# A change to a kernel

A Trainium2 kernel in Tile. Each change is traced through the code before it is run; then its result is given, and at the end why.

## The inputs

From the reference program:

~~~python
kernel_name = 'mk_hybrid_d1_jaxref_r4_5c9068'
~~~

The reference program's inputs, by name, type and shape:

~~~text
L0_attn_a_x: float32 [4, 1024, 256]
L0_attn_a_ln_gamma: float32 [256]
L0_attn_a_ln_beta: float32 [256]
L0_attn_a_w_qkv: float32 [256, 768]
L0_attn_a_b_qkv: float32 [768]
L0_attn_a_w_out: float32 [256, 256]
L0_attn_a_b_out: float32 [256]
L0_attn_b_Wk: float32 [64, 256]
L0_attn_b_Wv: float32 [64, 256]
L0_attn_b_Wq: float32 [64, 256]
L0_attn_b_Wo: float32 [256, 64]
L0_attn_b_ckw: float32 [64, 4]
L0_attn_b_ckb: float32 [64]
L0_attn_b_cvw: float32 [64, 4]
L0_attn_b_cvb: float32 [64]
L0_attn_b_cqw: float32 [64, 4]
L0_attn_b_cqb: float32 [64]
L0_attn_b_mW1: float32 [64, 64]
L0_attn_b_mW2: float32 [64, 64]
L0_attn_b_aW: float32 [64, 256]
L0_attn_b_ab: float32 [64]
L0_attn_b_eW: float32 [64, 256]
L0_attn_b_eb: float32 [64]
L0_attn_b_tW: float32 [64, 256]
L0_attn_b_tb: float32 [64]
L0_attn_b_norm_g: float32 [256]
L0_attn_b_gW: float32 [256, 256]
L0_attn_b_gb: float32 [256]
L0_ffn_weight: float32 [256, 256]
~~~

## The kernel

This version passes the check below. Parts that the changes do not touch are left out, as marked.

~~~python
from collections import deque
from contextlib import ExitStack
import concourse.bass as bass
import concourse.tile as tile
from concourse import mybir
from concourse.masks import make_identity
from concourse._compat import with_exitstack
F32 = mybir.dt.float32
AF = mybir.ActivationFunctionType
ALU = mybir.AluOpType
AX = mybir.AxisListType
PSUM = bass.MemoryType.PSUM
DRAM = bass.MemoryType.DRAM
P = 128
B, S, C = 4, 1024, 256
NT = S // P
H, HD = 16, 16
SL = 32
NG = H // 4
KR = HD + 1
VW = 8 * KR + SL - KR
D = 64
# ... lines 23 to 44 stand in the diff
    drp = ctx.enter_context(tc.tile_pool(name="drp", bufs=2, space=DRAM))
    ident = keep.tile([P, P], F32, name="ident")
    make_identity(nc, ident)
    nhalf = keep.tile([P, 8], F32, name="nhalf")
    G.memset(nhalf, -0.5)
    X = keep.tile([P, B, NT, C], F32, name="X")
    ffn = keep.tile([P, 2, C], F32, name="ffn")
    wo = keep.tile([P, 2, C], F32, name="wo")
    dq = [drk.tile([C, S], F32, name=f"dq{b}") for b in range(B)]
    dk = [drk.tile([C, S], F32, name=f"dk{b}") for b in range(B)]
    dv = [drk.tile([2, P, NT, VW], F32, name=f"dv{b}") for b in range(B)]
    dh = [drk.tile([P, 2, B, P], F32, name=f"dh{c}") for c in range(NT)]
    dzer = drk.tile([NG, N5], F32, name="dzer")
# ... lines 58 to 82 left out
    cst = ctx.enter_context(tc.tile_pool(name="cst2", bufs=1))
# ... lines 84 to 87 left out
    woT = cst.tile([D, C], F32, name="woT")
    gwT = cst.tile([P, 2, C], F32, name="gwT")
    gb_bc = cst.tile([P, C], F32, name="gb_bc")
# ... lines 91 to 101 left out
    thn = cst.tile([P, NT, B], F32, name="thn")
    fe = cst.tile([P, B, P], F32, name="fe")
    x1 = cst.tile([P, B, P], F32, name="x1")
    stp = ctx.enter_context(tc.tile_pool(name="stp", bufs=2))
    xsp = ctx.enter_context(tc.tile_pool(name="xsp", bufs=1))
# ... lines 107 to 109 left out
        w2 = stp.tile([D, B, D], F32, tag="w2", name=f"w2_{c}")
        return s1, s2, w2
    state = new_state(0)
    slp = ctx.enter_context(tc.tile_pool(name="slp", bufs=1))
    vp = ctx.enter_context(tc.tile_pool(name="vp", bufs=2))
# ... lines 115 to 124 stand in the diff
    def extra(t):
        return t.rearrange("(i r) n -> i r n", r=SL)[:, HD, :]
    units = [
        (k, b, tuple(range(g, g + N5 // w)))
        for k, (t0, w) in enumerate(BLOCKS)
        for b in range(B)
        for g in range(0, NG, N5 // w)
    ]
    U = len(units)
# ... lines 134 to 138 left out
    def load_keys(u, groups):
        if u >= U:
            return
        k, b, gs = units[u]
        for e in groups:
# ... lines 144 to 146 left out
            for i in range(4):
                h = 4 * gs[e] + i
                nc.sync.dma_start(kt[SL * i : SL * i + HD, :], dk[b][HD * h : HD * h + HD, :])
    def load_queries(u):
        if u >= U or u in qS:
# ... lines 152 to 156 left out
        for e, g in enumerate(gs):
            for i in range(4):
                h = 4 * g + i
                nc.sync.dma_start(
                    q[SL * i : SL * i + HD, e * w : (e + 1) * w], dq[b][HD * h : HD * h + HD, t0 : t0 + w]
                )
    def load_values(u):
        k, b, gs = units[u]
        if (k, b, gs[0] // 2) not in vals:
            v = vals[k, b, gs[0] // 2] = vp.tile([P, NT, VW], F32, tag="v", name=f"v_{u}")
            nc.sync.dma_start(v, dv[b][gs[0] // 2])
    nms = {}
    def maxima(u, n, pr):
        k, b, gs = units[u]
        j, hf = n // 2, n % 2
# ... lines 172 to 178 stand in the diff
                ps[:, e, :], lhsT=qS[u][o : o + SL, j * P : (j + 1) * P],
                rhs=kt[o : o + SL, hf * N5 : (hf + 1) * N5], start=True, stop=True,
            )
        V.tensor_reduce(nms[u][:, hf, 2 * pr : 2 * pr + 2, j], ps, AX.X, ALU.max, negate=True)
    def maxima_rows(u):
# ... lines 184 to 188 left out
        nt = ngp.tile([P, SL], F32, tag="nt", name=f"nt_{u}")
        V.transpose(nt, ng)
        d = drp.tile([4, SL, SL], F32, tag="d", name=f"d_{u}")
        nc.sync.dma_start(d.rearrange("k c r -> (k c) r"), nt)
        for i in range(4):
            nc.sync.dma_start(
                qS[u][SL * i + HD : SL * i + KR, :].rearrange("o (j k r) -> o j k r", k=4, r=SL),
                d[:, 4 * i : 4 * i + 4, :].rearrange("k j r -> j k r").unsqueeze(0),
            )
    pts = {}
# ... lines 199 to 205 stand in the diff
                T.matmul(
                    ps[:, e, g * w : (g + 1) * w], lhsT=kS[u, g][o : o + SL, kc * P : (kc + 1) * P],
                    rhs=qS[u][o : o + SL, g * w : (g + 1) * w], start=True, stop=True, skip_group_check=True,
                )
        pt = pts[u, kc, pr] = ptp.tile([P, 2, N5], F32, tag="pt", name=f"pt_{u}_{kc}_{pr}")
        A.activation(pt, ps, AF.Exp, scale=1.0 / HD**0.5)
    avs = {}
# ... lines 213 to 219 stand in the diff
            for i in range(4):
                o = (4 * (gs[part * len(gs) // 2] % 2) + i) * KR
                T.matmul(
                    avs[u][SL * i : SL * (i + 1), part * w : (part + 1) * w],
                    lhsT=v[:, kc, o : o + SL],
                    rhs=pts[u, kc, i // 2][:, i % 2, part * w : (part + 1) * w],
                    start=kc == 0 and part == 0, stop=kc == NT - 1, skip_group_check=True,
                )
        if kc == NT - 1 and parts[-1] == 1:
            a = pools["a"].tile([P, N5], F32, tag="a", name=f"a_{u}")
            V.tensor_copy(a, avs[u])
            for e, g in enumerate(gs):
                wb = BLOCKS[k][1]
                aS[k, b, g] = a[:, e * wb : (e + 1) * wb]
    xs_of = {}
    def finish(b, t):
        k = max(i for i, (t0, w) in enumerate(BLOCKS) if t0 <= t * P)
        o = t * P - BLOCKS[k][0]
        n = f"{b}_{t}"
# ... lines 239 to 245 stand in the diff
                    aS[k, b, g][:, o + e * P : o + (e + 1) * P], ident,
                )
            rd = small.tile([P, H], F32, tag="rd", name=f"rd_{n}_{e}")
            V.reciprocal(rd, tp[:, :, 0])
            V.tensor_tensor(
                out=at[:, e], in0=tp[:, :, 1:KR], in1=rd.unsqueeze(2).to_broadcast([P, H, HD]), op=ALU.mult
            )
# ... lines 253 to 259 stand in the diff
            dst = epp.tile([P, 2, 2, P], F32, tag="tT", name=f"{name}_{n}")
# ... lines 261 to 267 stand in the diff
            return ps
        def normed(name):
            src = [X[:, b, t + e, :] for e in ts]
            hn = epp.tile([P, 2, C], F32, tag="hn", name=f"{name}_{n}")
            norm_apply([hn[:, e, :] for e in ts], src, norm_stats(src, 2, f"{name}{n}"), 2)
            return hn
        Xi = X[:, b, t : t + 2, :]
        aT = turned(av, "aT")
# ... lines 276 to 281 left out
        V.tensor_add(Xi, Xi, times(hnT, ffn, "pf"))
        hd = normed("hd")
        yield 3
        hdT = turned(hd, "hdT")
        for e in ts:
            nc.sync.dma_start(dh[t + e][:, :, b, :], hdT[:, :, e, :])
        yield 1
# ... lines 289 to 295 stand in the diff
        yield 1
    carry = {}
    lanes = {"finish": [], "memory": [], "outputs": [], "before": []}
    at = {"half": 0}
    def start(lane, gen, key=None):
        lanes[lane].append([gen, at["half"], key])
    def piece(lane):
        w = lanes[lane][0]
        gap = next(w[0], None)
        if gap is None:
# ... lines 306 to 318 stand in the diff
    def theta(k):
        xs = xs_of.pop(k)
        n = BLOCKS[k][1] // P
        for h in range(0, n, 2):
            xh = xs[:, h : h + 2].rearrange("p c b t -> p (c b t)")
            u = pools["wk"].tile([P, N5], F32, tag="w", name=f"u_{k}_{h}")
            V.scalar_tensor_tensor(out=u, in0=xh, scalar=-1.0, in1=xh, op0=ALU.mult, op1=ALU.min)
            A.activation(u, u, AF.Exp)
            w = pools["wk"].tile([P, N5], F32, tag="w", name=f"w_{k}_{h}")
            V.tensor_scalar(w, u, 1.0, None, ALU.add)
            yield 1
            V.scalar_tensor_tensor(out=u, in0=w, scalar=-1.0, in1=u, op0=ALU.add, op1=ALU.subtract)
            A.activation(w, w, AF.Ln)
# ... lines 332 to 338 stand in the diff
                    T.matmul(ps[:, c, :, b], lhsT=w[:, o : o + P], rhs=ot, start=True, stop=True)
            c0 = BLOCKS[k][0] // P + h
            V.tensor_scalar(
                thn[:, c0 : c0 + 2, :], ps.rearrange("p c h b -> p c (h b)"), -0.01, None, ALU.mult
            )
            yield 1
    def load_hid(c):
        t = pools["hid"].tile([P, 2, B, P], F32, tag="hid", name=f"hid_{c}")
# ... lines 347 to 349 left out
    def chunk(c, box):
        wk, lp = pools["wk"], pools["lp"]
        full = [P, B, P]
        def work(name):
            return wk.tile(full, F32, tag="w", name=f"{name}_{c}")
        def own(name, shape=full, tag=None):
# ... lines 356 to 362 stand in the diff
        got = {}
        for what, w, cw in (("vk", wvk, cw_vk), ("qq", wqq, cw_qq)):
            ps = projected(w, f"{what}ps")
            r = wk.tile([P, B, P + 3], F32, tag="w", name=f"r{what}_{c}")
            if c == 0:
# ... lines 368 to 371 left out
            carry[what] = small.tile([P, B, 3], F32, tag=f"cy{what}", name=f"cy{what}_{c}", bufs=2)
# ... lines 373 to 377 left out
                    out=y, in0=r[:, :, j : j + P], scalar=cw[:, j : j + 1], in1=y, op0=ALU.mult, op1=ALU.add
                )
            yield 1
        vk, qq = got["vk"], got["qq"]
        ps = projected(wae, "aeps")
# ... lines 383 to 389 stand in the diff
        A.copy(nat, ps)
        sq = wk.tile([P, B, D], F32, tag="w", name=f"sqk_{c}")
        G.tensor_mul(sq, nat[:, :, D:], nat[:, :, D:])
# ... lines 393 to 404 stand in the diff
        V.tensor_copy(fe[:, :, 0:1], eta[:, :, 0:1])
        V.tensor_copy(x1[D:, :, 0:1], oma[D:, :, 0:1])
        V.memset(eta[:, :, 0:1], 0.0)
        V.memset(oma[:, :, 0:1], 0.0)
        def scan(dst, factor, added, r=slice(0, P)):
# ... lines 410 to 420 left out
        with nc.allow_non_contiguous_dma(reason="a column"):
            nc.sync.dma_start(el[D:, :], x1[:D, :, P - 1])
        yield 1
        ls = work("ls")
        scan(ls, eta, ident4)
# ... lines 426 to 432 stand in the diff
        V.tensor_mul(kqm, ps, ms)
        G.tensor_mul(qq, qq, au1)
        last = c + 1 == NT
        if not last:
            lT = small.tile([P, B], F32, tag="lT", name=f"lT_{c}")
# ... lines 438 to 444 left out
            for name, j, au, xe in (("d1", j1, au1, x1[:, :, P - 1 : P]), ("d2", j2, au2, el.unsqueeze(2))):
                d = own(name)
                t = work(f"{name}t")
                h = slice(0, D) if name == "d1" else slice(D, P)
                G.tensor_mul(d, j.unsqueeze(1).to_broadcast(full), au[:, :, P - 1 : P].to_broadcast(full))
                G.tensor_mul(t[h], ident.unsqueeze(1).to_broadcast(full)[h], xe[h].to_broadcast([D, B, P]))
                G.tensor_add(d[h], d[h], t[h])
                ds.append(d)
# ... lines 453 to 466 stand in the diff
        sn = own("sn", [P, B, D])
        A.activation(sn, zn, AF.Tanh, scale=0.5)
        V.scalar_tensor_tensor(out=dra[:, 2], in0=sn, scalar=1.0, in1=zn, op0=ALU.add, op1=ALU.mult)
        t1 = own("t1", [P, B, D])
# ... lines 471 to 490 stand in the diff
        sq = own("sq", [P, 3, B, D])
        A.activation(sq, dra, AF.Square)
        ss = small.tile([P, 3, B], F32, tag="ss", name=f"ss_{c}")
        V.tensor_reduce(ss, sq, AX.X, ALU.add)
        n2 = small.tile([P, B], F32, tag="n2", name=f"n2_{c}")
# ... lines 496 to 507 left out
        V.tensor_mul(rw, dra[:, 1], wb)
        if not last:
            al = work("al")
            for t, o in ((mT, 0), (lT, D)):
                G.tensor_mul(al[:, :, o : o + D], dra[:, 2], t.unsqueeze(2).to_broadcast([P, B, D]))
# ... lines 513 to 532 stand in the diff
                hp_[:, b, :], lhsT=dzw[:, b].rearrange("p e o -> p (e o)"), rhs=kqm[:, b, :], start=False, stop=True
            )
        h = own("h", tag="m1")
        A.activation(h, hp_, AF.Tanh, scale=0.5)
        V.scalar_tensor_tensor(out=h, in0=h, scalar=1.0, in1=hp_, op0=ALU.add, op1=ALU.mult)
# ... lines 538 to 557 stand in the diff
        ret = box["ret", c] = pools["op"].tile([D, B, P], F32, tag="ret", name=f"ret_{c}")
        A.activation(ret, rp, AF.Copy, scale=0.5)
        yield 1
    def output(c, box):
        op = pools["op"]
        ret, hidT = box.pop(("ret", c)), hids.pop(c)
        o2 = op.tile([P, B, C], F32, tag="o2", name=f"o2_{c}")
        gt = op.tile([P, B, C], F32, tag="gt", name=f"gt_{c}")
# ... lines 566 to 572 stand in the diff
            for b in (p.start, p.start + 1):
# ... lines 574 to 580 stand in the diff
                        ps[:, e, :], lhsT=hidT[:, cc, p.start + e, :], rhs=gwT[:, cc, :], start=cc == 0, stop=cc == 1
                    )
            V.tensor_tensor(
                out=gt[:, p, :], in0=ps, in1=gb_bc.unsqueeze(1).to_broadcast([P, 2, C]), op=ALU.add
            )
            yield 1
        r = rsqrt(ss, B, 1.0 / C, 1e-6, f"o{c}")
# ... lines 588 to 591 left out
        Xc = X[:, :, c, :]
        G.tensor_add(Xc, Xc, gt)
        yield 2
        xb = [X[:, b, c, :] for b in range(B)]
        rn = norm_stats(xb, B, f"e{c}")
# ... lines 597 to 610 stand in the diff
            V.tensor_add(gt[:, p, :], X[:, p, c, :], pf)
            yield 1
        nc.sync.dma_start(out[:, c * P : (c + 1) * P, :].rearrange("b p c -> p b c"), gt)
# ... lines 614 to 620 stand in the diff
            for t, w_, b_, r in (
                (cw_vk, cvw, cvb, slice(0, D)), (cw_vk, ckw, ckb, slice(D, P)),
                (cw_qq, cqw, cqb, slice(0, D)), (cw_qq, cqw, cqb, slice(D, P)),
            ):
                nc.sync.dma_start(t[r, 0:4], w_)
# ... lines 626 to 630 left out
            ng_bc = sp.tile([P, C], F32, name="ng_bc")
# ... lines 632 to 635 left out
        for n, (dst, lo, hi) in enumerate(((wvk, Wv, Wk), (wqq, Wq, Wq), (wae, aW, eW))):
            t = sp.tile([P, C], F32, tag="nat", name=f"nat{n}")
# ... lines 638 to 641 left out
        tn = sp.tile([D, C], F32, tag="nat", name="tn")
        nc.sync.dma_start(tn, tW)
        transposed(wt, tn, D, "wpst")
        yield 1
        wn = sp.tile([P, 2, D], F32, name="wn")
        nc.sync.dma_start(wn, Wo.rearrange("(oc p) i -> p oc i", p=P))
        gn = sp.tile([P, 2, C], F32, name="gn")
# ... lines 649 to 659 stand in the diff
        for i in range(4):
            G.tensor_copy(ident4[:, i, :], ident)
        G.memset(oa, -0.05 / D)
        G.memset(oe, 0.45 / D)
        G.memset(ot, 0.0)
# ... lines 665 to 676 left out
        yield 1
        m1 = sp.tile([D, P], F32, name="m1")
        m2 = sp.tile([D, P], F32, name="m2")
        G.memset(m1, 0.0)
        G.memset(m2, 0.0)
# ... lines 682 to 694 stand in the diff
            G.tensor_copy(w2[:, b, :], m2[:, :D])
        yield 1
    with tc.manual_schedule(engines={mybir.EngineType.PE}):
        with ExitStack() as s1_:
            cst1 = s1_.enter_context(tc.tile_pool(name="cst1", bufs=1))
            wg = cst1.tile([P, 2, 3 * C], F32, name="wg")
            bqk = cst1.tile([P, 4], F32, name="bqk")
            bo = cst1.tile([P, C], F32, name="bo")
            lnp = s1_.enter_context(tc.tile_pool(name="lnp", bufs=2))
            hTp = s1_.enter_context(tc.tile_pool(name="hTp", bufs=1))
            cmp_ = s1_.enter_context(tc.tile_pool(name="cmp", bufs=4))
            vtp = s1_.enter_context(tc.tile_pool(name="vtp", bufs=1))
            xts = {}
            def load_x(b, hf):
                t = lnp.tile([P, 4, C], F32, tag="x", name=f"x_{b}_{hf}")
                nc.sync.dma_start(t, x[b, hf * N5 : (hf + 1) * N5, :].rearrange("(n p) c -> p n c", p=P))
                xts[b, hf] = t
# ... lines 712 to 714 left out
            zer = lnp.tile([NG, N5], F32, tag="h", name="zer")
            V.memset(onz, 1.0)
            V.memset(zer, 0.0)
            nc.sync.dma_start(dzer, zer)
            for t in kslots:
                G.memset(t, 0.0)
                nc.sync.dma_start(extra(t), onz)
            for t in qslots:
# ... lines 723 to 729 stand in the diff
                gam = sp.tile([P, 2], F32, name="gam")
                bet = sp.tile([P, 2], F32, name="bet")
                bqr = sp.tile([P, 4], F32, name="bqr")
                bvT = sp.tile([P, 2], F32, name="bvT")
                bor = sp.tile([P, C], F32, name="bor")
                with nc.allow_non_contiguous_dma(reason="small constants"):
                    nc.sync.dma_start(gam, ln_gamma.rearrange("(cc p) -> p cc", p=P))
                    nc.sync.dma_start(bet, ln_beta.rearrange("(cc p) -> p cc", p=P))
                    nc.sync.dma_start(bqr, b_qkv[: 2 * C].rearrange("(n p) -> p n", p=P))
                    nc.sync.dma_start(bvT, b_qkv[2 * C :].rearrange("(n p) -> p n", p=P))
                    A.dma_start(bor, row(b_out))
                A.dma_start(wo, w_out.rearrange("(cc p) n -> p cc n", p=P))
# ... lines 742 to 748 stand in the diff
                            ob[:, n : n + 1], lhsT=raw[:, cc, n * P : (n + 1) * P], rhs=bet[:, cc : cc + 1],
                            start=cc == 0, stop=cc == 1,
                        )
                V.tensor_add(bqk, ob[:, 0:4], bqr)
# ... lines 753 to 759 stand in the diff
                ones = sp.tile([P, P], F32, name="ones")
# ... lines 761 to 767 stand in the diff
                V.tensor_scalar(sc[:, 1:2], sc[:, 0:1], 0.5, None, ALU.mult)
                V.tensor_scalar(sc[:, 2:3], sc[:, 0:1], -0.5, None, ALU.mult)
                pos = sp.tile([P, 2, C], F32, name="pos")
                V.tensor_scalar(pos, fw, sc[:, 1:2], sc[:, 0:1], ALU.is_gt, ALU.mult)
# ... lines 772 to 778 stand in the diff
            vtile = vtp.tile([P, 2, NT, VW], F32, name="vtile")
            G.memset(vtile, 0.0)
            for g in range(2):
                for i in range(NT):
                    G.memset(vtile[:, g, i, : 8 * KR].rearrange("p (h d) -> p h d", d=KR)[:, :, 0:1], 1.0)
            def project(b):
                hT = hTp.tile([P, 2, S], F32, tag="hT", name=f"hT_{b}")
                for hf in range(2):
                    if (b, hf) not in xts:
                        load_x(b, hf)
                    xt = xts[b, hf]
                    h = lnp.tile([P, 4, C], F32, tag="h", name=f"h_{b}_{hf}")
                    st = small.tile([P, 4, 6], F32, tag="ln_st", name=f"st_a{b}{hf}")
                    mv = small.tile([P, 4, 2], F32, tag="ln_mv", name=f"mv_a{b}{hf}")
                    r = small.tile([P, 6, 4], F32, tag="rr", name=f"rr_a{b}{hf}")
# ... lines 794 to 806 left out
                    yield 3
                    for i in range(4):
                        V.tensor_scalar(
                            h[:, i, :], xt[:, i, :], mv[:, i, 0:1], r[:, 4, i : i + 1], ALU.subtract, ALU.mult
                        )
# ... lines 812 to 818 stand in the diff
                        yield 1
                    Xh = X[:, b, 4 * hf : 4 * hf + 4, :]
                    G.tensor_add(Xh, xt, bo.unsqueeze(1).to_broadcast([P, 4, C]))
                    G.tensor_mul(h, h, r[:, 5, :].unsqueeze(2).to_broadcast([P, 4, C]))
                    G.tensor_add(Xh, Xh, h)
                for n in (0, 2, 1, 3):
# ... lines 825 to 831 stand in the diff
                            )
                        c = cmp_.tile([P, N5], F32, tag="c", name=f"c_{b}_{n}_{hf}")
                        A.activation(c, ps, AF.Identity, bias=bqk[:, n : n + 1])
                        nc.sync.dma_start(dst[:, o], c)
                        yield 1
# ... lines 837 to 843 stand in the diff
                            T.matmul(
                                ps[:, e, :], lhsT=hT[:, cc, o : o + P], rhs=wg[:, cc, 2 * C :],
                                start=cc == 0, stop=cc == 1,
                            )
                    for e in range(2):
                        V.tensor_copy(
                            vh[:, :, i + e, :, 1:], ps[:, e, :].rearrange("p (g h d) -> p g h d", g=2, d=HD)
                        )
# ... lines 852 to 867 stand in the diff
                        start("finish", tile_of(t), u)
            def room_for(u):
                if u >= 8:
# ... lines 871 to 876 stand in the diff
                if todo:
                    mu, n = todo[0]
                    maxima(mu, n, 1 - pr)
                    if pr == 1:
                        todo.popleft()
                        if n == NT - 1:
                            pend = mu
                if u is not None:
                    scores(u, kc, pr)
# ... lines 886 to 892 stand in the diff
                        load_keys(u + 1, range(1, 4))
                    if kc == 3:
                        if u + 2 < U and units[u + 2][0] == 0 and units[u + 2][1] != units[u + 1][1]:
                            through("before", lambda key: key == "batch")
                        load_queries(u + 2)
                        load_keys(u + 2, (0,))
                        if u + 1 < U:
# ... lines 900 to 911 stand in the diff
                    if kc == NT - 2:
                        room_for(u)
# ... lines 914 to 924 stand in the diff
                        if c + 1 < c1:
                            hids[c + 1] = load_hid(c + 1)
# ... lines 927 to 935 stand in the diff
                    load_keys(u, (0,))
                load_values(0)
                start("before", project(1), "batch")
# ... lines 939 to 953 stand in the diff
            pools["lp"] = ph.enter_context(tc.tile_pool(name="lp", bufs=1))
# ... lines 955 to 973 stand in the diff
_INS = [f'L0_attn_a_{n}' for n in _A] + [f'L0_attn_b_{n}' for n in _B] + ['L0_ffn_weight']
_OUTS = [((B, S, C), 'float32')]
def kernel(**inputs):
    import numpy as _np
    import concourse.bacc as _bacc
    import concourse.tile as _tile
    from concourse import mybir as _mybir
    from concourse.bass_utils import run_bass_kernel_spmd as _run
    nc = _bacc.Bacc("TRN2", target_bir_lowering=False, num_devices=1)
    arrays, args = {}, []
    for name in _INS:
        a = _np.ascontiguousarray(inputs[name])
        arrays[f"in_{name}_dram"] = a
        args.append(nc.dram_tensor(f"in_{name}_dram", a.shape, _mybir.dt.from_np(a.dtype), kind="ExternalInput").ap())
    for i, (shape, dtype) in enumerate(_OUTS):
        dt = _mybir.dt.from_np(_np.dtype(dtype))
        args.append(nc.dram_tensor(f"out_{i}_dram", shape, dt, kind="ExternalOutput").ap())
    with _tile.TileContext(nc) as tc:
        tile_hybrid(tc, *args)
# ... lines 993 to 995 left out
~~~

## The check

Each version is built for the chip and then run in the instruction-level simulator with its race detector on. The run must end, and the outputs must be finite and agree with the reference within bounds. A version can fail by a data race, a semaphore race, a deadlock, NaN or inf, wrong values, a read of memory that it has not written, or a refusal by the build. The simulator fills memory that was never written with NaN and refuses most reads of bytes that still belong to an earlier tile. Tile gives a tile its slot at its first write; tiles of one tag take their slots in the order in which the code first writes them, while other ready work may be reordered; a deadlock over slots is found when the kernel is built.

## Change 1, to the kernel above

~~~diff
--- before.py
+++ after.py
@@ -23,22 +23,24 @@
 N5 = 512
 EPS_LN = 1e-5
 BLOCKS = ((0, 512), (512, 256), (768, 256))
-class Counted:
-    def __init__(self, engine):
-        self.engine, self.columns = engine, 0
-    def matmul(self, out, **kw):
-        self.columns += max(2 * out.free_size(), 240)
-        self.engine.matmul(out, **kw)
-    def transpose(self, out, *args):
-        self.columns += max(2 * out.free_size(), 240)
-        self.engine.transpose(out, *args)
+class Ring:
+    def __init__(self, banks, n):
+        self.banks, self.n, self.used = banks, n, 0
+    def one(self):
+        i = self.used % self.n
+        self.used += 1
+        return self.banks[:, i, :]
+    def two(self):
+        i, j = sorted((self.used % self.n, (self.used + 1) % self.n))
+        self.used += 2
+        return self.banks[:, i : j + 1 : j - i, :]
 @with_exitstack
 def tile_hybrid(ctx: ExitStack, tc: tile.TileContext, x, ln_gamma, ln_beta, w_qkv, b_qkv, w_out, b_out,
                 Wk, Wv, Wq, Wo, ckw, ckb, cvw, cvb, cqw, cqb, mW1, mW2, aW, ab, eW, eb, tW, tb,
                 norm_g, gW, gb, ffn_w, out):
     nc = tc.nc
     V, G, A = nc.vector, nc.gpsimd, nc.scalar
-    T = Counted(nc.tensor)
+    T = nc.tensor
     keep = ctx.enter_context(tc.tile_pool(name="keep", bufs=1))
     small = ctx.enter_context(tc.tile_pool(name="small", bufs=4))
     drk = ctx.enter_context(tc.tile_pool(name="drk", bufs=1, space=DRAM))
@@ -115,10 +117,16 @@
     ngp = ctx.enter_context(tc.tile_pool(name="ngp", bufs=2))
     ptp = ctx.enter_context(tc.tile_pool(name="ptp", bufs=4))
     epp = ctx.enter_context(tc.tile_pool(name="epp", bufs=1))
-    avp = ctx.enter_context(tc.tile_pool(name="avp", bufs=1, space=PSUM))
+    psp = ctx.enter_context(tc.tile_pool(name="psp", bufs=1, space=PSUM))
+    ring = Ring(psp.tile([P, 7, N5], F32, name="ring"), 7)
     pools = {"a": ctx.enter_context(tc.tile_pool(name="asp", bufs=8))}
-    def mps(shape, name):
-        return pools["m"].tile(shape, F32, tag="m", name=name)
+    def mps(shape):
+        n = 1
+        for d in shape[1:]:
+            n *= d
+        t = ring.one()[: shape[0], :n]
+        names = "abc"[: len(shape) - 1]
+        return t.rearrange(f"p ({' '.join(names)}) -> p {' '.join(names)}", **dict(zip(names, shape[1:])))
     kslots = [slp.tile([P, S], F32, name=f"kslot{i}") for i in range(5)]
     qslots = [slp.tile([P, N5], F32, name=f"qslot{i}") for i in range(3)]
     ngs = [slp.tile([P, SL], F32, name=f"ng{i}") for i in range(2)]
@@ -172,7 +180,7 @@
         kt = kS[u, j * len(gs) // 4]
         if u not in nms:
             nms[u] = ngp.tile([P, 2, 4, 4], F32, tag="nm", name=f"nm_{u}")
-        ps = pools["x"].tile([P, 2, N5], F32, tag="s", name=f"mx_{u}_{n}_{pr}")
+        ps = ring.two()
         for e in range(2):
             o = SL * (2 * pr + e)
             T.matmul(
@@ -199,7 +207,7 @@
     def scores(u, kc, pr):
         k, b, gs = units[u]
         w = BLOCKS[k][1]
-        ps = pools["s"].tile([P, 2, N5], F32, tag="s", name=f"sc_{u}_{kc}_{pr}")
+        ps = ring.two()
         for g in range(len(gs)):
             for e in range(2):
                 o = SL * (2 * pr + e)
@@ -213,7 +221,7 @@
     def weigh(u, kc, parts):
         k, b, gs = units[u]
         if kc == 0 and parts[0] == 0:
-            avs[u] = avp.tile([P, N5], F32, tag="av", name=f"av_{u}")
+            avs[u] = psp.tile([P, N5], F32, tag="av", name=f"av_{u}")
         v = vals[k, b, gs[0] // 2]
         w = N5 // 2
         for part in parts:
@@ -239,7 +247,7 @@
         ts = range(2)
         at = epp.tile([P, 2, H, HD], F32, tag="at", name=f"at_{n}")
         for e in ts:
-            tp = mps([P, H, SL], f"tp_{n}_{e}")
+            tp = mps([P, H, SL])
             for g in range(NG):
                 T.transpose(
                     tp[:, 4 * g : 4 * g + 4, :].rearrange("p h s -> p (h s)"),
@@ -253,7 +261,7 @@
             yield 1
         av = at.rearrange("p e h d -> p e (h d)")
         def turned(src, name):
-            ps = mps([P, 2, 2, P], f"{name}p_{n}")
+            ps = mps([P, 2, 2, P])
             for e in ts:
                 for cc in range(2):
                     T.transpose(ps[:, cc, e, :], src[:, e, cc * P : (cc + 1) * P], ident)
@@ -261,7 +269,7 @@
             A.copy(dst, ps)
             return dst
         def times(srcT, w, name):
-            ps = mps([P, 2, C], f"{name}_{n}")
+            ps = mps([P, 2, C])
             for e in ts:
                 for cc in range(2):
                     T.matmul(ps[:, e, :], lhsT=srcT[:, cc, e, :], rhs=w[:, cc, :], start=cc == 0, stop=cc == 1)
@@ -289,7 +297,7 @@
         if k not in xs_of:
             xs_of[k] = xsp.tile([P, BLOCKS[k][1] // P, 2, P], F32, tag="xs", name=f"xs_{k}")
         hf = slice(D * (b // 2), D * (b // 2) + D)
-        tps = mps([P, 2, P], f"tps_{n}")
+        tps = mps([P, 2, P])
         for cc in range(2):
             T.matmul(tps[hf], lhsT=wt[:, cc, :], rhs=hdT[:, cc], start=cc == 0, stop=cc == 1)
         A.activation(xs_of[k][hf, o // P : o // P + 2, b % 2, :], tps[hf], AF.Identity, bias=b_t[hf])
@@ -306,13 +314,13 @@
             lanes[lane].pop(0)
         else:
             w[1] = at["half"] + gap
-    def beside(most=1):
+    def beside(most):
         at["half"] += 1
         for lane in lanes:
             while lanes[lane] and lanes[lane][0][1] <= at["half"] and most > 0:
-                c = T.columns
+                n = ring.used
                 piece(lane)
-                most -= T.columns > c
+                most -= ring.used > n
     def through(lane, first=lambda key: True):
         while lanes[lane] and first(lanes[lane][0][2]):
             piece(lane)
@@ -332,7 +340,7 @@
             G.tensor_sub(w, w, u)
             V.scalar_tensor_tensor(out=w, in0=xh, scalar=0.0, in1=w, op0=ALU.max, op1=ALU.add)
             yield 2
-            ps = mps([P, 2, 2, 2], f"thp_{k}_{h}")
+            ps = mps([P, 2, 2, 2])
             for c in range(2):
                 for b in range(2):
                     o = (2 * c + b) * P
@@ -356,7 +364,7 @@
             return lp.tile(shape, F32, tag=tag or name, name=f"{name}_{c}")
         hidT = hids[c]
         def projected(w, name):
-            ps = mps(full, f"{name}_{c}")
+            ps = mps(full)
             for cc in range(2):
                 T.matmul(ps, lhsT=w[:, cc, :], rhs=hidT[:, cc], start=cc == 0, stop=cc == 1)
             return ps
@@ -383,7 +391,7 @@
         sg = work("sg")
         A.activation(sg, ps, AF.Tanh, bias=b_ae, scale=0.5)
         yield 1
-        ps = mps(full, f"natp_{c}")
+        ps = mps(full)
         for b in range(B):
             T.transpose(ps[:, b, :], vk[:, b, :], ident)
         nat = own("nat")
@@ -393,12 +401,12 @@
         kk = small.tile([P, B], F32, tag="kk", name=f"kk_{c}")
         V.tensor_reduce(kk, sq, AX.X, ALU.add)
         yield 1
-        pa = mps(full, f"pa_{c}")
+        pa = mps(full)
         T.matmul(flat(pa), lhsT=oa, rhs=flat(sg)[:D, :], start=True, stop=True)
         oma = own("oma", tag="m1")
         A.activation(oma, pa, AF.Identity, bias=off[:, 0:1])
         yield 1
-        pe = mps(full, f"pe_{c}")
+        pe = mps(full)
         T.matmul(flat(pe), lhsT=oe[D:, :], rhs=flat(sg)[D:, :], start=True, stop=True)
         eta = own("eta", tag="m2")
         A.activation(eta, pe, AF.Identity, bias=off[:, 1:2])
@@ -426,7 +434,7 @@
         yield 1
         ms = own("ms")
         scan(ms, oma, ls)
-        ps = mps(full, f"kqp_{c}")
+        ps = mps(full)
         for b in range(B):
             T.matmul(ps[:, b, :], lhsT=vk[D:, b, :], rhs=qq[D:, b, :], start=True, stop=True)
         kqm = own("kqm")
@@ -453,14 +461,14 @@
             d1, d2 = ds
         yield 1
         s1, s2, w2 = box["state"]
-        zT = mps([D, B, P], f"zT_{c}")
+        zT = mps([D, B, P])
         for b in range(B):
             T.matmul(zT[:, b, :], lhsT=s1[D:, b, 0, :], rhs=vk[D:, b, :], start=True, stop=True)
         aT = own("aT", [D, B, P])
         A.activation(aT, zT, AF.Tanh, scale=0.5)
         V.scalar_tensor_tensor(out=aT, in0=aT, scalar=1.0, in1=zT, op0=ALU.add, op1=ALU.mult)
         yield 1
-        zn = mps([P, B, D], f"zn_{c}")
+        zn = mps([P, B, D])
         for b in range(B):
             T.matmul(zn[:, b, :], lhsT=vk[D:, b, :], rhs=s1[D:, b, 0, :], start=True, stop=True)
         dra = own("dra", [P, 3, B, D])
@@ -471,20 +479,20 @@
         V.scalar_tensor_tensor(out=t1, in0=sn, scalar=-1.0, in1=dra[:, 2], op0=ALU.add, op1=ALU.mult)
         V.scalar_tensor_tensor(out=t1, in0=t1, scalar=-0.5, in1=sn, op0=ALU.mult, op1=ALU.add)
         yield 2
-        prT = mps([D, B, P], f"prT_{c}")
+        prT = mps([D, B, P])
         for b in range(B):
             T.matmul(prT[:, b, :], lhsT=s2[:D, b, :], rhs=aT[:, b, :], start=True, stop=True)
         rT = own("rT", [D, B, P], tag="sq")
         V.scalar_tensor_tensor(out=rT, in0=prT, scalar=0.5, in1=vk[:D], op0=ALU.mult, op1=ALU.subtract)
         yield 1
-        prn = mps([P, B, D], f"prn_{c}")
+        prn = mps([P, B, D])
         for b in range(B):
             T.matmul(prn[:, b, :], lhsT=aT[:, b, :], rhs=s2[:D, b, :], start=True, stop=True)
         V.scalar_tensor_tensor(
             out=dra[:, 1], in0=prn, scalar=0.5, in1=nat[:, :, :D], op0=ALU.mult, op1=ALU.subtract
         )
         yield 1
-        da = mps([P, B, D], f"da_{c}")
+        da = mps([P, B, D])
         for b in range(B):
             T.matmul(da[:, b, :], lhsT=rT[:, b, :], rhs=w2[:, b, :], start=True, stop=True)
         V.scalar_tensor_tensor(out=dra[:, 0], in0=t1, scalar=1.0, in1=da, op0=ALU.add, op1=ALU.mult)
@@ -513,20 +521,20 @@
         yield 3
         if not last:
             after = new_state(c + 1)
-            p2 = mps([P, B, D], f"p2_{c}")
+            p2 = mps([P, B, D])
             for b in range(B):
                 T.matmul(p2[:, b, :], lhsT=d2[:, b, :], rhs=s2[:, b, :], start=True, stop=False)
                 T.matmul(p2[:, b, :], lhsT=al[:, b, :], rhs=rw[:, b, :], start=False, stop=True)
             A.copy(after[1], p2)
             yield 1
-            p1 = mps([P, B, D], f"p1_{c}")
+            p1 = mps([P, B, D])
             for b in range(B):
                 T.matmul(p1[:, b, :], lhsT=d1[:, b, :], rhs=s1[:, b, 0, :], start=True, stop=False)
                 T.matmul(p1[:, b, :], lhsT=kl[:, b, :], rhs=dzw[:, b, 0, :], start=False, stop=True)
             V.tensor_copy(after[0][:, :, 0, :], p1)
             A.copy(after[0][:, :, 1, :], p1)
             yield 1
-        hp_ = mps(full, f"hp_{c}")
+        hp_ = mps(full)
         for b in range(B):
             T.matmul(hp_[:, b, :], lhsT=s1[:, b].rearrange("p e o -> p (e o)"), rhs=qq[:, b, :], start=True, stop=False)
             T.matmul(
@@ -538,20 +546,20 @@
         hau = own("hau", tag="m2")
         G.tensor_mul(hau, h, au2)
         if not last:
-            pw = mps([D, B, D], f"pw_{c}")
+            pw = mps([D, B, D])
             for b in range(B):
                 T.transpose(pw[:, b, :], after[1][:D, b, :], ident[:D, :D])
             A.copy(after[2], pw)
             box["state"] = after
         yield 1
-        ah = mps(full, f"ah_{c}")
+        ah = mps(full)
         for b in range(B):
             T.matmul(ah[:, b, :], lhsT=aT[:, b, :], rhs=h[:D, b, :], start=True, stop=True)
         ahm = work("ahm")
         V.tensor_mul(ahm, ah, ms)
         yield 1
         through("outputs")
-        rp = mps([D, B, P], f"rp_{c}")
+        rp = mps([D, B, P])
         for b in range(B):
             T.matmul(rp[:, b, :], lhsT=s2[:, b, :], rhs=hau[:, b, :], start=True, stop=False)
             T.matmul(rp[:, b, :], lhsT=rw[:, b, :], rhs=ahm[:, b, :], start=False, stop=True)
@@ -566,7 +574,7 @@
         ss = small.tile([P, B], F32, tag="oss", name=f"oss_{c}")
         pairs = [slice(0, 2), slice(2, 4)]
         for p in pairs:
-            ps = mps([P, 2, C], f"ops_{c}_{p.start}")
+            ps = mps([P, 2, C])
             for e in range(2):
                 T.matmul(ps[:, e, :], lhsT=ret[:, p.start + e, :], rhs=woT, start=True, stop=True)
             A.copy(o2[:, p, :], ps)
@@ -574,7 +582,7 @@
                 A.activation(gt[:, b, :], o2[:, b, :], AF.Square, accum_out=ss[:, b : b + 1])
             yield 1
         for p in pairs:
-            ps = mps([P, 2, C], f"gps_{c}_{p.start}")
+            ps = mps([P, 2, C])
             for e in range(2):
                 for cc in range(2):
                     T.matmul(
@@ -597,14 +605,14 @@
         norm_apply([o2[:, b, :] for b in range(B)], xb, rn, B)
         yield 3
         for p in pairs:
-            ps = mps([P, 2, 2, P], f"oth_{c}_{p.start}")
+            ps = mps([P, 2, 2, P])
             for e in range(2):
                 for cc in range(2):
                     T.transpose(ps[:, cc, e, :], o2[:, p.start + e, cc * P : (cc + 1) * P], ident)
             hT = op.tile([P, 2, 2, P], F32, tag="hT", name=f"ohT_{c}_{p.start}")
             A.copy(hT, ps)
             yield 1
-            pf = mps([P, 2, C], f"opf_{c}_{p.start}")
+            pf = mps([P, 2, C])
             for e in range(2):
                 for cc in range(2):
                     T.matmul(pf[:, e, :], lhsT=hT[:, cc, e, :], rhs=ffn[:, cc, :], start=cc == 0, stop=cc == 1)
@@ -614,7 +622,7 @@
     def memory_setup(sp):
         def transposed(dst, src, rows, name):
             for cc in range(2):
-                ps = mps([P, P], f"{name}{cc}")
+                ps = mps([P, P])
                 T.transpose(ps[:, :rows], src[:rows, cc * P : (cc + 1) * P], ident[:rows, :rows])
                 V.tensor_copy(dst[:, cc, :], ps[:, :rows])
         with nc.allow_non_contiguous_dma(reason="small constants"):
@@ -649,11 +657,11 @@
         nc.sync.dma_start(gn, gW.rearrange("(oc p) i -> p oc i", p=P))
         for oc in range(2):
             o = slice(oc * P, (oc + 1) * P)
-            ps = mps([P, P], f"wops{oc}")
+            ps = mps([P, P])
             T.transpose(ps[:D, :], wn[:, oc, :], ident)
             V.tensor_copy(woT[:, o], ps[:D, :])
             for ic in range(2):
-                ps = mps([P, P], f"gwps{oc}{ic}")
+                ps = mps([P, P])
                 T.transpose(ps, gn[:, oc, ic * P : (ic + 1) * P], ident)
                 V.tensor_tensor(out=gwT[:, ic, o], in0=ps, in1=ng_bc[:, o], op=ALU.mult)
             yield 1
@@ -682,13 +690,13 @@
         nc.sync.dma_start(m1[:, D:], mW1)
         nc.sync.dma_start(m2[:, :D], mW2)
         s1, s2, w2 = state
-        ps1 = mps([P, D], "m1ps")
+        ps1 = mps([P, D])
         T.transpose(ps1, m1, ident[:D, :D])
         for b in range(B):
             for e in range(2):
                 V.tensor_copy(s1[:, b, e, :], ps1)
         yield 1
-        ps2 = mps([P, D], "m2ps")
+        ps2 = mps([P, D])
         T.transpose(ps2, m2, ident[:D, :D])
         for b in range(B):
             V.tensor_copy(s2[:, b, :], ps2)
@@ -723,7 +731,7 @@
                 G.memset(t, 0.0)
             for t in ngs:
                 V.memset(t, 0.0)
-            with tc.tile_pool(name="set", bufs=1) as sp, tc.tile_pool(name="setp", bufs=2, space=PSUM) as spp:
+            with tc.tile_pool(name="set", bufs=1) as sp:
                 raw = sp.tile([P, 2, 3 * C], F32, name="raw")
                 A.dma_start(raw, w_qkv.rearrange("(cc p) n -> p cc n", p=P))
                 fw = sp.tile([P, 2, C], F32, name="fw")
@@ -742,7 +750,7 @@
                 A.dma_start(fw, ffn_w.rearrange("(oc p) i -> p oc i", p=P))
                 for cc in range(2):
                     V.tensor_scalar(wg[:, cc, :], raw[:, cc, :], gam[:, cc : cc + 1], None, ALU.mult)
-                ob = spp.tile([P, 6], F32, tag="fps", name="ob")
+                ob = mps([P, 6])
                 for n in range(6):
                     for cc in range(2):
                         T.matmul(
@@ -753,7 +761,7 @@
                 V.tensor_add(bvT, ob[:, 4:6], bvT)
                 bvb = sp.tile([P, 2, P], F32, name="bvb")
                 G.tensor_copy(bvb, bvT.unsqueeze(2).to_broadcast([P, 2, P]))
-                ps = spp.tile([P, C], F32, tag="fps", name="bops")
+                ps = mps([P, C])
                 for cc in range(2):
                     T.matmul(ps, lhsT=bvb[:, cc, :], rhs=wo[:, cc, :], start=cc == 0, stop=cc == 1)
                 V.tensor_add(bo, ps, bor)
@@ -761,7 +769,7 @@
                 G.memset(ones, 1.0)
                 asum = sp.tile([P, 1], F32, name="asum")
                 V.tensor_reduce(asum, fw, AX.XY, ALU.add, apply_absolute_value=True)
-                tot = spp.tile([P, 1], F32, tag="tot", name="tot", bufs=1)
+                tot = mps([P, 1])
                 T.matmul(tot, lhsT=ones, rhs=asum, start=True, stop=True)
                 sc = sp.tile([P, 3], F32, name="sc")
                 V.tensor_scalar(sc[:, 0:1], tot, 1.0 / (C * C), 1e-5, ALU.mult, ALU.max)
@@ -772,7 +780,7 @@
                 V.tensor_scalar(fw, fw, sc[:, 2:3], sc[:, 0:1], ALU.is_lt, ALU.mult)
                 V.tensor_sub(pos, pos, fw)
                 for ic in range(2):
-                    ps = spp.tile([P, C], F32, tag="fps", name=f"fps{ic}")
+                    ps = mps([P, C])
                     for oc in range(2):
                         T.transpose(ps[:, oc * P : (oc + 1) * P], pos[:, oc, ic * P : (ic + 1) * P], ident)
                     V.tensor_copy(ffn[:, ic, :], ps)
@@ -812,7 +820,7 @@
                         if i % 2:
                             yield 1 + i // 2
                     for cc in range(2):
-                        ps = mps([P, N5], f"hps_{b}_{hf}_{cc}")
+                        ps = mps([P, N5])
                         for i in range(4):
                             T.transpose(ps[:, i * P : (i + 1) * P], h[:, i, cc * P : (cc + 1) * P], ident)
                         A.copy(hT[:, cc, hf * N5 : (hf + 1) * N5], ps)
@@ -825,7 +833,7 @@
                     dst = (dq if n < 2 else dk)[b][(n % 2) * P : (n % 2) * P + P, :]
                     for hf in range(2):
                         o = slice(hf * N5, (hf + 1) * N5)
-                        ps = mps([P, N5], f"cps_{b}_{n}_{hf}")
+                        ps = mps([P, N5])
                         for cc in range(2):
                             T.matmul(
                                 ps, lhsT=wg[:, cc, n * P : (n + 1) * P], rhs=hT[:, cc, o], start=cc == 0, stop=cc == 1
@@ -837,7 +845,7 @@
                 v = vtile
                 vh = v[:, :, :, : 8 * KR].rearrange("p g t (h d) -> p g t h d", d=KR)
                 for i in range(0, NT, 2):
-                    ps = mps([P, 2, C], f"vps_{b}_{i}")
+                    ps = mps([P, 2, C])
                     for e in range(2):
                         o = (i + e) * P
                         for cc in range(2):
@@ -852,16 +860,17 @@
                     yield 1
                 for g in range(2):
                     nc.sync.dma_start(dv[b][g], v[:, g])
-            with tc.tile_pool(name="mp0", bufs=6, space=PSUM) as mp0:
-                pools["m"] = mp0
-                for _ in project(0):
-                    pass
+            for _ in project(0):
+                pass
             left = [B * (w // P) for t0, w in BLOCKS]
             def ended(u):
                 k, b, gs = units[u]
                 def tile_of(t):
                     yield from finish(b, t)
                     left[k] -= 2
+                    if left[k] == 0:
+                        yield from theta(k)
+                        left[k] = None
                 if gs[-1] == NG - 1:
                     t0, w = BLOCKS[k]
                     for t in range(t0 // P, (t0 + w) // P, 2):
@@ -871,6 +880,7 @@
                     last = max(v for v in range(U) if units[v][:2] == units[u - 8][:2])
                     through("finish", lambda key: key <= last)
             todo = deque((u, n) for u in range(U) for n in range(NT))
+            MOST = ((1, 0), (2, 0))
             LEAD = 3
             def half(u, kc, pr):
                 pend = None
@@ -886,7 +896,7 @@
                 if pend is not None:
                     maxima_rows(pend)
             late = None
-            def unit(u, halves):
+            def unit(u):
                 nonlocal late
                 for kc in range(NT):
                     if kc == 0:
@@ -900,12 +910,9 @@
                             load_values(u + 1)
                     for pr in range(2):
                         half(u, kc, pr)
-                        if late is not None:
-                            if halves:
-                                weigh(*late, (pr,))
-                            elif pr == 1:
-                                weigh(*late, (0, 1))
-                            if pr == 1 and late[1] == NT - 1:
+                        if late is not None and pr == 1:
+                            weigh(*late, (0, 1))
+                            if late[1] == NT - 1:
                                 ended(late[0])
                         yield pr
                     late = (u, kc)
@@ -914,11 +921,10 @@
             box = {"state": state}
             def memory():
                 for k, (t0, w) in enumerate(BLOCKS):
-                    while left[k]:
+                    while left[k] is not None:
                         yield 1
                     c0, c1 = t0 // P, (t0 + w) // P
                     hids[c0] = load_hid(c0)
-                    yield from theta(k)
                     for c in range(c0, c1):
                         yield from chunk(c, box)
                         start("outputs", output(c, box))
@@ -927,9 +933,6 @@
                             yield 1
             n0 = sum(1 for k, _, _ in units if k == 0)
             with ExitStack() as ph:
-                pools["s"] = ph.enter_context(tc.tile_pool(name="sps", bufs=3, space=PSUM))
-                pools["x"] = pools["s"]
-                pools["m"] = ph.enter_context(tc.tile_pool(name="mps", bufs=1, space=PSUM))
                 sp2 = ph.enter_context(tc.tile_pool(name="set2", bufs=1))
                 for u in range(2):
                     load_queries(u)
@@ -939,15 +942,15 @@
                 for _ in range(NT + LEAD):
                     for pr in range(2):
                         half(None, None, pr)
-                        beside()
+                        beside(1)
                 for u in range(n0):
                     b = units[u][1]
                     if units[u][2][0] == 0 and 0 < b < B - 1:
                         start("before", project(b + 1), "batch")
                     if u == 2:
                         start("before", memory_setup(sp2))
-                    for pr in unit(u, True):
-                        beside()
+                    for pr in unit(u):
+                        beside(MOST[0][pr])
                 through("before")
         with ExitStack() as ph:
             pools["wk"] = ph.enter_context(tc.tile_pool(name="wk", bufs=3))
@@ -955,19 +958,13 @@
             pools["op"] = ph.enter_context(tc.tile_pool(name="op", bufs=1))
             pools["hid"] = ph.enter_context(tc.tile_pool(name="hidp", bufs=2))
             start("memory", memory())
-            with tc.tile_pool(name="sps2", bufs=3, space=PSUM) as sps, tc.tile_pool(
-                name="mps2", bufs=1, space=PSUM
-            ) as mp2:
-                pools["s"], pools["x"], pools["m"] = sps, sps, mp2
-                for u in range(n0, U):
-                    for pr in unit(u, True):
-                        beside()
-                weigh(*late, (0, 1))
-                ended(late[0])
-            with tc.tile_pool(name="mps3", bufs=7, space=PSUM) as mp3:
-                pools["m"] = mp3
-                while any(lanes.values()):
-                    beside(3)
+            for u in range(n0, U):
+                for pr in unit(u):
+                    beside(MOST[1][pr])
+            weigh(*late, (0, 1))
+            ended(late[0])
+            while any(lanes.values()):
+                beside(3)
 _A = ['x', 'ln_gamma', 'ln_beta', 'w_qkv', 'b_qkv', 'w_out', 'b_out']
 _B = ['Wk', 'Wv', 'Wq', 'Wo', 'ckw', 'ckb', 'cvw', 'cvb', 'cqw', 'cqb', 'mW1', 'mW2', 'aW', 'ab', 'eW', 'eb', 'tW', 'tb',
       'norm_g', 'gW', 'gb']
~~~

### Trace

1. The hunks in diff order.
   - `Counted` goes and `Ring` arrives (`one`, `two`); `T = nc.tensor`.
   - `avp` becomes `psp`, holding one tile `[P, 7, N5]` for the ring and tag `av`. `mps` loses its name argument and returns a view of a ring bank.
   - `maxima` and `scores` take `ring.two()`; `weigh` takes its `av` tile from `psp`.
   - `finish`, `theta`, `chunk`, `output`, `memory_setup`, the setup block and `project` call `mps(shape)`.
   - `beside(most)` counts ring uses instead of columns.
   - `theta(k)` moves from `memory` to the end of `tile_of`, with `left[k] = None` as its signal.
   - `MOST` gives 1/0 and 2/0 pieces per half; `weigh` runs both parts at `pr == 1`.
   - The pools `setp`, `mp0`, `sps`, `mps`, `sps2`, `mps2` and `mps3` go.

2. PSUM space. The ring takes 7 x 512 x 4 = 14336 bytes, seven banks; `av` takes 2048. The total is 16384 bytes per partition, exactly the eight banks. Every printed PSUM pool besides `psp` is removed, and no printed line still reads `pools["s"]`, `["x"]`, `["m"]` or `spp`.

3. Ring indices. Uses 0 to 6 of `one` give banks 0 to 6, and use 7 gives bank 0. For `two` at used = 0: (0, 1), slice `0:2:1`. At used = 4: (4, 5). At used = 6: sorted(6, 0) = (0, 6), slice `0:7:6`, which by slice rules holds 0 and 6, two banks. Each `ps[:, e, :]` lies within one 2 KiB bank. The activation and the reduce read both through one free-dimension step of 3072 elements; dim 0 still names the partitions, as the Trainium skill's SBUF and PSUM pages require.

4. View shapes in `mps`. `[P, H, SL]`: n = 512. `[P, 2, 2, P]`: 512, three names. `[P, 2, 2, 2]`: 8. `[D, B, P]`: 64 rows, 512 columns. `[P, 6]` gives `p (a) -> p a`. All are at most 512 columns, and the three letters suffice because no shape has more than four dims.

5. Does any view outlive seven further ring uses in code order? That would give wrong values, since the ring is one tile and an overwrite is legal.
   - `maxima` and `scores` read `ps` in the same call.
   - In `finish`, `tp` is read by `reciprocal` and `tensor_tensor` before the yield; `turned` copies at once; the printed `times` feeds `tensor_add` directly; `tps` goes to an activation at once.
   - In `chunk`, `pa`, `pe`, `zT`, `zn`, `prT`, `prn`, `da`, `p2`, `p1`, `hp_`, `pw`, `ah` and `rp` are each read before the next yield. `zn` is read twice, by the tanh and the multiply, both before `yield 2`. `through("outputs")` stands before `rp` is taken and after `ah` was read into `ahm`.
   - `output` and `memory_setup` read before each yield. The setup block has no interleaving: `ob` is read twice before `bops`.
   Lines 276 to 281 and 368 to 371 are left out. In the printed lines no view crosses a yield.

6. Bank conflicts. Reuse of a bank by PE follows its V or A reader in program order, in the same tile; same-bank pairs of two engines within a tensor are serialised. The K=32 matmuls of `maxima` and `scores` use row tiles 0, 32, 64 and 96, and PE against PE has queue order only. The Trainium skill's PSUM page warns that different row tiles must not write one bank at once. In one call e = 0 and e = 1 have different banks; `scores` with two groups repeats the same `o` for one `e`, hence the same row tile. Between two users of a bank a reader stands: the new write waits for the old reader, which waited for the old matmuls. Views start at column 0, so successive users overlap; only `tps[hf]` may miss an earlier half, and that is another quadrant.

7. Written-bits. Each ring group begins with `start=True`; no group stays open across a yield, so no other user clears it midway. `av` has its own bank: at kc = 0 part 0 each quadrant i starts, and part 1 with start False finds cleared bits and overwrites. Calling `(0, 1)` together keeps that order.

8. `pt` slots, 4 buffers. At kc = 0 two are written. At kc = 1 two more, then `weigh(u, 0, (0, 1))` frees the first two; kc = 2 takes them. The maximum live is four, and the releasing matmuls precede the next scores on PE. The exp that frees a ring bank therefore never needs a later PE instruction. Closed.

9. Does `theta` find `pools["wk"]`? `n0` = 16, and `left[0]` starts at 16, minus 4 per batch. `ended(15)` runs in unit 16 at kc = 0, `pr == 1`, since `late` lags one kc; that is the second phase, after `wk` is opened. `theta(0)` therefore runs there. All `xs` parts are written first because the finish lane is FIFO, and `xs_1` is created only after `theta(0)` popped `xs_0`. `memory` leaves its wait only at `None`, after the `thn` writes are in the code.

10. Now `theta(1)` may interleave with chunks 0 to 3 in tag `w` of three slots. Can four live tiles lock? `theta` writes `u` and `w` in one piece; `u` dies at `G.tensor_sub(w, w, u)`, with nothing needed from the chunk, and `w` lives until its PE matmuls. The chunk's printed tiles across yields are one at a time: `sg` (to `pe`), `ls`, `al` (`yield 3` follows it, then `p2`), `ahm`. The trip with `sg`, `u`, `w` fills three; `sq` then waits for `u`, which frees itself. For `al` no new tile is needed. `vk` and `qq` cannot sit in this tag beside `sg` and `sq`, or the earlier version would already need four. Lines 410 to 420 are left out; no printed line makes a cycle.

11. Halved rate: `MOST[0]` is (1, 0), so the before lane advances once per kc. The danger is `through("before", key == "batch")`, which stops if `memory_setup` (key None) is at the front. At u = 2, kc = 3, `project(1)` must be done or be first: it was started before everything, so it is. At u = 6, kc = 3, batch 2 is needed, and `memory_setup`, started at u = 2, stands ahead of `project(2)`. `project(1)` has 16 ring pieces plus gaps: about 28 halves, 22 of them in the lead-in, so it ends within unit 0 or soon after. From u = 2 the lane has 16 steps in units 2 and 3 alone, with no finish work before `ended(3)` in unit 4. The printed setup yields come to roughly a dozen. Units 4 to 6 add 19 more steps, at most about 16 spent by two finish tiles. So the setup is over well before u = 6, and `project(2)` is reached and forced. At u = 10 `project(3)` is first. Some setup yields are left out, but the margin is wide.

12. Other forced points: `room_for` still drives the finish lane, now with `theta` included, which needs only `wk`. The call for u = 20 forces key 15, in phase two. The last loop runs every lane with `beside(3)`, so `memory` gets its `None`.

13. Weighing. No fault stands. The riskiest new access is the wrapped pair of banks 0 and 6 and, with it, reuse of a bank by a later view; it is closed by every printed reader preceding the next yield. The interleaving of `theta` in tag `w` comes next, closed by `G.tensor_sub(w, w, u)` freeing `u` alone. A pass is forecast.

Verdict before the run: it passes the check (chance of passing: 81 in 100).

### Result

The version passed the check.

## Why change 1 passed

A near version deadlocked:

~~~text
DeadlockException: Deadlock detected!
Tile hid_4_9616 (needed by I-9617, InstDMACopy from kernel.py::355) is waiting for a slot of tag 'hid' of pool 'hidp' (bufs=2); all of that tag's slots are held by hid_2_7646, hid_3_8640.
Tile v_29_9243 (needed by I-9244, InstDMACopy from kernel.py::175) is waiting for a slot of tag 'v' of pool 'vp' (bufs=2); all of that tag's slots are held by v_27_8468, v_28_8867.
Tile xs_2_8823 (needed by I-8826, InstActivation from kernel.py::303) is waiting for a slot of tag 'xs' of pool 'xsp' (bufs=1); all of that tag's slots are held by xs_1_5958.
[cut]
~~~

From that version to this one:

~~~diff
--- before.py
+++ after.py
@@ -869,4 +869,7 @@
                     yield from finish(b, t)
                     left[k] -= 2
+                    if left[k] == 0:
+                        yield from theta(k)
+                        left[k] = None
                 if gs[-1] == NG - 1:
                     t0, w = BLOCKS[k]
@@ -919,9 +922,8 @@
             def memory():
                 for k, (t0, w) in enumerate(BLOCKS):
-                    while left[k]:
+                    while left[k] is not None:
                         yield 1
                     c0, c1 = t0 // P, (t0 + w) // P
                     hids[c0] = load_hid(c0)
-                    yield from theta(k)
                     for c in range(c0, c1):
                         yield from chunk(c, box)
~~~

The place most easily broken is where `theta(k)` is written relative to the next block's finish tiles. Pool `xsp` has `bufs=1`, so the first write of `xs_2` waits for every read of `xs_1`, and those reads are in `theta(1)`.

In the near version `theta` was called by `memory`, in `yield from theta(k)`, only after all chunks of the earlier block. The finish lane could therefore write into `xs_2` in the code before `theta(1)` had been written. The message shows this: `xs_2_8823`, needed by an InstActivation, waits while `xs_1_5958` holds the only slot. The waits on `hid` and `v` stand beside it. The message is cut, so the full cycle is not shown; likely the queued activation holds up chunk work that must finish before `theta(1)`.

In this version `if left[k] == 0:` followed by `yield from theta(k)` runs inside the last `tile_of`. The finish lane takes pieces only from its first entry, so no `xs` tile of block k+1 is written before `theta(k)` is. `while left[k] is not None` keeps `memory` from entering a chunk before the `thn` writes are in the code. The rule comes from the code and the slot order stated in the check.

The trace in hindsight. Step 9 decided it: FIFO lane, `xs_1` created after `theta(0)` was written, `memory` held until `None`. It ran only block 0 to 1; the same lines cover 1 to 2.

False: step 11, "The printed setup yields come to roughly a dozen". The printed `yield 1` lines of `memory_setup` give six, two of them from the `oc` loop; the lower count only widens the margin, though some lines are left out. Its 16 steps hold: `beside(MOST[0][pr])` gives 1 and 0, a zero budget takes no piece, and `w[1] = at["half"] + gap` with the printed gaps of at least 1 stops a generator after one piece per call, so two units of eight `kc` give 16. Its "about 28 halves" is the sum of the printed gaps of `project`.

Steps 5, 10 and 11 rest partly on left-out lines. Step 10's claim about `vk` and `qq` leans on the earlier version. The pass settles slots at the build, and ring lifetimes and the batch order in the simulator; row-tile order on a chip is not run.

To carry over. When generators on separate lanes write and read a tile of a `bufs=1` tag, check that the code writes the last reader of one tile before the first write of the next, whichever lane advances first.
